# A change to a kernel

A Trainium2 kernel in raw Bass. Each change is traced through the code before it is run; then its result is given, and at the end why.

## The inputs

From the reference program:

~~~python
kernel_name = 'mk_gnn_preln_d2_gnn_r8_4cfd62'
~~~

The reference program's inputs, by name, type and shape:

~~~text
x: float32 [6250, 128]
src: int32 [200000]
dst: int32 [200000]
edge_attr_64: float32 [200000, 64]
edge_weight: float32 [200000]
L0_gnn_We1: float32 [64, 128]
L0_gnn_be1: float32 [128]
L0_gnn_We2: float32 [128, 128]
L0_gnn_be2: float32 [128]
L0_gnn_Wt: float32 [1, 128]
L0_gnn_bt: float32 [128]
L0_gnn_Wn1: float32 [256, 128]
L0_gnn_bn1: float32 [128]
L0_gnn_Wn2: float32 [128, 128]
L0_gnn_bn2: float32 [128]
L1_gnn_W1: float32 [128, 128]
L1_gnn_b1: float32 [128]
L1_gnn_W2: float32 [128, 128]
L1_gnn_b2: float32 [128]
~~~

## The kernel

This version passes the check below. Parts that the changes do not touch are left out, as marked.

~~~python
from contextlib import ExitStack
import concourse.bass as bass
from concourse import mybir
F32 = mybir.dt.float32
F32R = mybir.dt.float32r
BF16 = mybir.dt.bfloat16
F16 = mybir.dt.float16
I32 = mybir.dt.int32
ALU = mybir.AluOpType
ACT = mybir.ActivationFunctionType
AX = mybir.AxisListType
P = 128
D = 128
# ... lines 14 to 16 left out
EPS = 1e-5
NT = -(-N_NODES // P)
GT = 7
NG = NT // GT
N_PAD = NT * P
assert NG * GT == NT
TB = 4
BLK = TB * P
RING = 4
NPAIR = -(-N_EDGES // (2 * BLK * RING)) * RING
NBODY = NPAIR // RING
NB = 2 * NPAIR
NTILE = NB * TB
E_PAD = NTILE * P
W_LOG2 = 6
W = 1 << W_LOG2
ACC = N_PAD + W
NBP = 98
NBJ = NB // NBP
assert NBP * NBJ == NB
# ... lines 37 to 42 stand in the diff
CK = CW * TP
VTS = (6, 6, 4, 4)
VT1 = 4
VH = max(VTS) // 2
VH1 = VT1 // 2
CB = 12
LC = NBODY - 1
NW0 = RING * LC
NLB = NW0 // CB
NSTEP = NLB // 2
LBODY = 2 * NSTEP - 1
NWIN = NW0 + CB * NSTEP
# ... lines 55 to 57 left out
C_NODES = NWIN * CW
assert NLB * CB == NW0 and 2 * NSTEP == NLB and NWG * NH == NWIN and NH <= P and CK <= 512 and LBODY + 1 < NBODY
assert len(VTS) == RING
ROUND = 1.5 * 2.0 ** 23
VISIT = 2048
MAX_VISITS = -(-NTILE // min(min(VTS), VT1))
assert all(v % 2 == 0 for v in VTS + (VT1,)) and NTILE < VISIT and VISIT * (NTILE + 1) < 2 ** 24
SLOTS = ((), (), (0, 1, 2), (3, 4, 5), (6, 7), (), (8, 9), (10, 11))
assert sum(SLOTS, ()) == tuple(range(CB))
NP3 = 3
def gnn_program(nc, x, ea, ew, src, src_tiles, dst_tiles, dst_blocks, We1, be1, We2, be2, Wt, bt, Wn1, bn1, Wn2, bn2,
                W1, b1, W2, b2, out):
    ctx = ExitStack()
    with ctx:
        def sb(name, shape, dt=F32):
            return ctx.enter_context(nc.sbuf_tensor(name, shape, dt))
# ... lines 74 to 77 left out
        table0 = dram("table0", (N_PAD, D))
        table1 = dram("table1", (N_PAD, NP3 * D), BF16)
        base_d = dram("base_d", (NB,), I32)
        great_d = dram("great_d", (NB,), I32)
        tleast_d = dram("tleast_d", (NTILE,), I32)
        tgreat_d = dram("tgreat_d", (NTILE,), I32)
        win_d = dram("win_d", (NWIN,), I32)
        counts_d = dram("counts_d", (NW0, P, CSUM))
        xs = sb("xs", [P, NT, D])
        nodes = sb("nodes", [P, NT, D])
        acc = sb("acc", [P, 2, ACC])
        stats = sb("stats", [P, NT, 6])
        mean = sb("mean", [P, NT])
        half = sb("half", [P, NT])
        var = sb("var", [P, NT])
        rstd = sb("rstd", [P, NT])
        count_n = sb("count_n", [P, NT])
        shift = sb("shift", [P, NT])
        we1 = sb("we1", [P, D])
        we2 = sb("we2", [P, D])
        wn1a = sb("wn1a", [P, D])
        wn1b = sb("wn1b", [P, D])
        wn2 = sb("wn2", [P, D])
        w1 = sb("w1", [P, D])
        w2 = sb("w2", [P, D])
        cols = sb("cols", [P, 5])
        be1_c, be2_c, bt_c, b1_c, wt_c = (cols[:, i:i + 1] for i in range(5))
        bn1_r = sb("bn1_r", [P, D])
        bn2_r = sb("bn2_r", [P, D])
        b2_r = sb("b2_r", [P, D])
# ... lines 108 to 110 left out
        CROW = CB * CW
        VP = max(max(VTS), VT1)
        sizes = [EC, RING * BLK, RING * 2 * BLK, 2 * BLK]
        arena = sb("arena", [P, max(sum(sizes) + 2 * BLK + max(NTILE, 2 * CSUM),
                                    2 * (NTILE + VP) + CB * CSUM + VT1 * (P + CK) // 2)])
        assert CB * CSUM <= ACC
# ... lines 117 to 121 left out
        at = sum(sizes) + 2 * BLK
        src_i = arena[:, at:at + NTILE].bitcast(I32)
        count_stages = [arena[:, at + i * CSUM:at + (i + 1) * CSUM] for i in (0, 1)]
        KEYS = 2 * (NTILE + VP)
        nodes_flat = nodes[:, :, :].rearrange("p t d -> p (t d)")
        keys0, keys1 = nodes_flat[:, 0:KEYS], arena[:, 0:KEYS]
        (src_b0, key0), (src_b1, key1) = ([k[:, i * (NTILE + VP):(i + 1) * (NTILE + VP)] for i in range(2)]
# ... lines 129 to 134 left out
        src_t = nodes_flat[:, KEYS:KEYS + NTILE]
        assert KEYS + VH * (P + CK) <= NT * D
        at = KEYS
        own_sums = arena[:, at:at + CB * CSUM].rearrange("p (i a n) -> p i a n", i=CB, a=NT)
        dense_edges = arena[:, at:at + NTILE]
        at += CB * CSUM
        hot_src1, hot_key1 = one_hot_tiles(arena[:, at:], 2 * VH1)
        stored_sums = acc[:, 1, 0:CB * CSUM].rearrange("p (i a n) -> p i a n", i=CB, a=NT)
        dst_t = sb("dst_t", [P, NTILE], I32)
        least = sb("least", [NBP, NBJ], I32)
        great = sb("great", [NBP, NBJ], I32)
# ... lines 146 to 152 stand in the diff
        win_low = sb("win_low", [P, 1])
        win_n = sb("win_n", [P, 5])
        win_i = sb("win_i", [P, NWG], I32)
        win_row = sb("win_row", [1, NWIN], I32)
        win_off = sb("win_off", [P, NWIN])
        iota_b = sb("iota_b", [P, P], F16)
        iota_k = sb("iota_k", [P, CK], F16)
        zeros = sb("zeros", [1, CK], BF16)
        rel = sb("rel", [P, NTILE])
        idx = sb("idx", [P, RING, 2 * TB], I32)
        RROW = RING * 2 * TB * D
        big = sb("big", [P, RROW * NP3 // 2])
        assert RROW * NP3 // 2 == RROW + 2 * 2 * TB * D
        rows = big[:, 0:RROW].rearrange("p (u q t d) -> p u q t d", u=RING, q=2, t=TB)
# ... lines 167 to 173 stand in the diff
        half_at = RROW + 2 * TB * D - GT * D
# ... lines 175 to 181 stand in the diff
        meets, firsts = (nodes_flat[:, i * NTILE:(i + 1) * NTILE] for i in (2, 3))
        assert 4 * NTILE <= NT * D and NTILE == EC
        hot = sb("hot", [P, 2, 2, TB, W], F32R)
        hot_sum = sb("hot_sum", [P, 2, 2, W], F32R)
        hot1 = hot[:, 0, 0, :, :].rearrange("p t w -> p (t w)").bitcast(BF16).rearrange("p (q t w) -> p q t w", q=2, t=TB)
        BANK = 512
        ps = ctx.enter_context(nc.psum_tensor("ps", [P, 8 * BANK], F32))
        p_hid = [ps[:, q * BANK:(q + 1) * BANK] for q in (0, 1)]
# ... lines 190 to 197 left out
        p_turn, p_prod = ([ps[:, q * BANK:q * BANK + GT * D].rearrange("p (t d) -> p t d", t=GT) for q in pair]
                          for pair in ((0, 4), (2, 6)))
        ident = sb("ident", [P, P])
        x_loaded = [sem(f"x_loaded{g}") for g in range(NG)]
        params_loaded = sem("params_loaded")
        dst_loaded = sem("dst_loaded")
        dst_tiles_loaded = sem("dst_tiles_loaded")
        consts_made = sem("consts_made")
        base_made = sem("base_made")
        base_stored = sem("base_stored")
        base_loaded = sem("base_loaded")
        sweeps_made = sem("sweeps_made")
        dve_chain = sem("dve_chain")
        var_made = sem("var_made")
        root_made = sem("root_made")
        stats_made = sem("stats_made")
        normed = sem("normed")
# ... lines 215 to 218 left out
        xh_made = sem("xh_made")
        table0_stored = sem("table0_stored")
        table1_stored = [sem(f"table1_stored{s}") for s in (0, 1)]
# ... lines 222 to 224 left out
        gathered = [[sem(f"gathered{u}{q}") for q in (0, 1)] for u in range(RING)]
# ... lines 226 to 228 left out
        pairs_begun = sem("pairs_begun")
# ... lines 230 to 233 left out
        pre_made = sem("pre_made")
# ... lines 235 to 249 left out
        normed1 = sem("normed1")
        turned1 = sem("turned1")
        acc1_made = sem("acc1_made")
        idx1_loaded = [sem(f"idx1_loaded{u}") for u in range(RING)]
        gathered1 = [[sem(f"gathered1{u}{q}") for q in (0, 1)] for u in range(RING)]
        slot1_free = sem("slot1_free")
# ... lines 256 to 272 left out
        parts_first = sem("parts_first")
        left_made = sem("left_made")
        parts_second = sem("parts_second")
        parts_made = sem("parts_made")
# ... lines 277 to 283 left out
        def load_params(engine):
            return (engine.value_load(params[0:1, 0:1], min_val=1, max_val=MAX_SWEEPS),
                    engine.value_load(params[0:1, 1:2], min_val=0, max_val=NBODY - LBODY - 1),
                    engine.value_load(params[0:1, 2:3], min_val=LBODY + 1, max_val=MAX_SWEEPS * NBODY),
                    engine.value_load(params[0:1, 3:4], min_val=LBODY + 1, max_val=NBODY))
        def body_at(start, b):
            return nc.s_assert_within(start + b, 0, NBODY - 1,
                                      skip_runtime_bounds_check_because="b ends at NBODY - start")
        def early_group(b, u):
            return b + (u * LC - 1) if u else LC - b
        def load_sums(engine, at):
            engine.dma_start(stored_sums.rearrange("p i a n -> p i (a n)"),
                             counts_d[bass.ds(at, CB), :, :].rearrange("w p c -> p w c")).then_inc(sums_loaded, 16)
        def group(ap, g):
            return ap[:, bass.ds(g * GT, GT)]
        def acc_group(g, which=0):
            v = acc[:, which, 0:N_PAD].rearrange("f (p t) -> f t p", t=NT)
# ... lines 301 to 313 stand in the diff
                sp.dma_start(we1[q * K_EDGE:(q + 1) * K_EDGE, :], We1).then_inc(params_loaded, 16)
            with nc.allow_non_contiguous_dma(reason="five columns"):
                for i, b in enumerate((be1, be2, bt, b1, Wt.rearrange("a p -> (a p)"))):
                    sp.dma_start(cols[:, i:i + 1], b.rearrange("(p a) -> p a", a=1)).then_inc(params_loaded, 16)
# ... lines 318 to 337 stand in the diff
                if not first:
                    for q in (0, 1):
                        sp.wait_ge(gathered[u][q], b * (16 * TB))
                sp.dma_start(idx[:, u, :], src[bass.ds(pair, 1), :, :].rearrange("a p t -> p (a t)"))\
                  .then_inc(idx_loaded[u], 16)
                if not first:
                    sp.wait_ge(hid_mm, b * (2 * RING) + (2 * u + 2 - 2 * RING))
                sp.dma_start(ea_s[:, u, :], ea[bass.ds(pair, 1), :, :].rearrange("a p c -> p (a c)"))\
                  .then_inc(ea_loaded[u], 16)
                if not first:
                    sp.wait_ge(ef_made, b * (2 * RING) + (2 * u + 2 - 2 * RING))
                sp.dma_start(tw[:, u, :, :].rearrange("p q c -> p (q c)"), ew_v[bass.ds(pair, 1), :].to_broadcast([P, 2 * BLK]))\
# ... lines 350 to 355 stand in the diff
                sp.dma_start(t0[:, bass.ds(g * GT, GT), :], nodes[:, bass.ds(g * GT, GT), :]).then_inc(table0_stored, 16)
            sp.wait_ge(table0_stored, 16 * NG)
# ... lines 358 to 363 stand in the diff
            with sp.If(sweeps > 1):
                with sp.Fori(1, sweeps) as s:
                    with sp.Fori(0, NBODY) as b:
                        for u in range(RING):
                            load_pair(b, s * NBODY + b, u, False)
            sp.wait_ge(acc_added, sweeps * NB)
            sp.dma_start(count_n[:, :], acc[0:1, 1, 0:N_PAD].rearrange("a (p t) -> a p t", t=NT)).then_inc(counts_moved, 16)
# ... lines 371 to 374 left out
            for u in range(RING):
                pair = start * RING + u
                sp.dma_start(idx[:, u, :], src[bass.ds(pair, 1), :, :].rearrange("a p t -> p (a t)"))\
                  .then_inc(idx1_loaded[u], 16)
            t1 = table1.rearrange("(p t) d -> p t d", t=NT)
            for g in range(NG):
                sp.wait_ge(parts_made, g + 1)
                sp.dma_start(t1[:, g * GT:(g + 1) * GT, :], parts[:, g % 2].rearrange("p t i d -> p t (i d)"))\
                  .then_inc(table1_stored[g % 2], 16)
            def load_indices(b, u, done):
                for q in (0, 1):
                    sp.wait_ge(gathered1[u][q], done * (16 * TB))
                pair = body_at(start, b) * RING + u
                sp.dma_start(idx[:, u, :], src[bass.ds(pair, 1), :, :].rearrange("a p t -> p (a t)"))\
                  .then_inc(idx1_loaded[u], 16)
            with sp.Fori(1, NSTEP) as k:
# ... lines 391 to 393 left out
            with sp.Fori(LBODY, bodies) as b:
                for u in range(RING):
                    load_indices(b, u, b)
            with sp.If(sweeps > 1):
                body = sp.alloc_register("body")
                sp.reg_mov(body, bodies)
                with sp.Fori(1, sweeps) as s:
                    with sp.Fori(0, bodies) as b:
                        done = sp.snap(body, min_val=1, max_val=MAX_SWEEPS * NBODY)
# ... lines 403 to 405 left out
            ov = out.rearrange("p (t d) -> p t d", d=D)
            with sp.Fori(0, NG) as g:
                sp.wait_ge(out_made, g + 1)
                sp.dma_start(ov[:, bass.ds(g * GT, GT), :], xs[:, bass.ds(g * GT, GT), :]).then_inc(out_stored, 16)
            sp.wait_ge(out_stored, 16 * NG)
        @block.gpsimd
        def _(pool):
            pool.memset(ident[:, :], 0.0).then_inc(consts_made, 1)
            pool.memset(ones[:, :].bitcast(F32), 1.0).then_inc(consts_made, 1)
            pool.iota(iota_s[:, :], pattern=[[1, W]], base=0, channel_multiplier=0,
                      allow_small_or_imprecise_dtypes=True).then_inc(consts_made, 1)
            for to, pattern, base, step in ((iota_b, [[1, P]], 0, 0), (iota_k, [[1, CK]], 0, 0),
                                            (blk_up, [[1, NB]], 1, 0),
                                            (win_low, [[0, 1]], 0, CW), (win_off, [[CK, NWIN]], 0, 0)):
                pool.iota(to[:, :], pattern=pattern, base=base, channel_multiplier=step,
                          allow_small_or_imprecise_dtypes=True).then_inc(consts_made, 1)
            pool.memset(zeros[:, :], 0.0).then_inc(consts_made, 1)
            pool.wait_ge(consts_made, 9)
            pool.affine_select(out=ident[:, :], in_=ident[:, :], compare_op=ALU.not_equal, fill=1.0,
                               base=0, pattern=[[-1, P]], channel_multiplier=1).then_inc(consts_made, 1)
# ... lines 426 to 435 stand in the diff
                        bass.IndirectOffsetOnAxis(ap=idx[:, u, at:at + 1], axis=0))\
                        .then_inc(landed[u][q], 16)
# ... lines 438 to 443 stand in the diff
                return rows1[:, u, q, t].rearrange("p i d -> p (i d)")
            pool.wait_ge(table0_stored, 16 * NG)
# ... lines 446 to 479 stand in the diff
                act.wait_ge(var_made, which)
                act.activation(var[:, :], var[:, :], ACT.Sqrt).then_inc(root_made, 1)
            root(1)
            act.wait_ge(stats_made, 1)
            for g in range(NG):
                if g >= 2:
                    act.wait_ge(turned, g - 1)
                    act.wait_ge(xh_made, g - 1)
                for t in range(g * GT, (g + 1) * GT):
                    i = act.activation(stages[g % 2][:, t - g * GT, :], xs[:, t, :], ACT.Relu,
                                       bias=shift[:, t:t + 1], scale=rstd[:, t:t + 1])
                i.then_inc(normed, 1)
            act.wait_ge(sweeps_made, 1)
            sweeps, start, total, bodies = load_params(act)
# ... lines 494 to 519 left out
            def store_counts(b, u):
# ... lines 521 to 523 left out
                act.activation(count_stages[u % 2].rearrange("p (a n) -> p n a", n=CW),
                               p_c0.rearrange("p (n a) -> p n a", a=TP)[:, :, 0:NT], ACT.Copy).then_inc(c_moved, 1)
                act.wait_ge(c_moved, n + 2)
                act.dma_start(counts_d[bass.ds(early_group(b, u), 1), :, :].rearrange("a p c -> p (a c)"), count_stages[u % 2])\
                   .then_inc(c_stored[u % 2], 16)
            def sweep(s, counted):
                for u in range(RING):
                    pair_step(s * NBODY, u, u)
                if counted:
                    pass_entries()
                if counted:
                    for b in range(1, NBODY):
# ... lines 536 to 538 left out
                else:
                    with act.Fori(1, NBODY) as b:
                        for u in range(RING):
                            pair_step(s * NBODY + b, u, RING)
                message(s * NB + (NB - 4), 0)
                message(s * NB + (NB - 2), 1)
            act.wait_ge(params_loaded, 16 * N_PARAMS)
            for i in (0, 1):
                act.sem_inc(c_stored[i], 16)
            sweep(0, True)
            with act.If(sweeps > 1):
                with act.Fori(1, sweeps) as s:
                    sweep(s, False)
            act.wait_ge(acc_added, sweeps * NB)
            for g in range(NG):
                if g >= 2:
                    act.wait_ge(upd_mm, g - 1)
                act.activation(stages[g % 2], acc_group(g), ACT.Copy).then_inc(acc_staged, 1)
            root(2)
            act.wait_ge(stats_made, 2)
            act.wait_ge(keys_moved, 1)
            for g in range(NG):
                for u in range(GT):
                    t = g * GT + u
                    i = act.activation(nodes[:, t, :],
# ... lines 564 to 573 stand in the diff
                    act.activation(own_sums[:, i, :, :].rearrange("p a n -> p n a"),
                                   p_c[i % 2].rearrange("p (n a) -> p n a", a=TP)[:, :, 0:NT], ACT.Copy).then_inc(c_moved, 1)
            def step(k, last):
                act.wait_ge(rows_done, k * 3 + 1)
                load_sums(act, k * (2 * CB) + CB)
                move_counts(k, sum(SLOTS[:5], ()))
                if not last:
                    act.wait_ge(rows_done, k * 3 + 2)
# ... lines 582 to 588 left out
            with act.Fori(1, NSTEP - 1) as k:
                step(k, False)
            step(NSTEP - 1, True)
            for g in range(NG):
# ... lines 593 to 595 left out
                act.activation(stages[g % 2], p_turn[g % 2], ACT.Relu, bias=b1_c).then_inc(hid2_made, 1)
        @block.tensor
        def _(pe):
            pe.wait_ge(consts_made, 10)
            pe.wait_ge(params_loaded, 16 * N_PARAMS)
            for g in range(NG + 1):
                if g < NG:
                    pe.wait_ge(normed, g + 1)
                    if g >= 2:
                        pe.wait_ge(stage2_made, g - 1)
                    for u in range(GT):
                        i = pe.transpose(p_turn[g % 2][:, u, :], stages[g % 2][:, u, :], ident[:, :])
                    i.then_inc(turned, 1)
                m = g - 1
                if m >= 0:
# ... lines 611 to 613 left out
                    for u in range(GT):
                        i = pe.matmul(p_prod[m % 2][:, u, :], stages2[m % 2][:, u, :], wn1a[:, :], start=True, stop=True)
                    i.then_inc(prod_made, 1)
            pe.wait_ge(sweeps_made, 1)
            sweeps, start, total, bodies = load_params(pe)
            hot_f = hot[:, :, :, :, :].bitcast(F32)
            def hidden_products(b, u, n, first):
# ... lines 621 to 623 left out
                for q in (0, 1):
                    k = slice(q * K_EDGE, (q + 1) * K_EDGE)
# ... lines 626 to 703 left out
            pe.wait_ge(nodes_made, NG)
            pe.sem_inc(c_moved, 1)
# ... lines 706 to 717 left out
            for g in range(NG):
                pe.wait_ge(normed1, g + 1)
# ... lines 720 to 724 left out
            pe.wait_ge(acc1_made, NG)
            pe.sem_inc(slot1_free, RING)
            def sum_rows(b, u):
                n = b * (2 * RING) + 2 * u
                pe.wait_ge(hot1_made, n + 2)
                for q in (0, 1):
                    pe.wait_ge(gathered1[u][q], b * (16 * TB) + 16 * TB)
# ... lines 732 to 735 left out
                i.then_inc(slot1_free, 1)
# ... lines 737 to 750 left out
            pe.wait_ge(normed1, NG)
# ... lines 752 to 759 left out
            with pe.Fori(1, NSTEP) as k:
# ... lines 761 to 771 left out
            with pe.Fori(LBODY, total) as b:
                for u in range(RING):
                    sum_rows(b, u)
            pe.wait_ge(acc1_added, total * (2 * RING))
            pe.wait_ge(rows_added, 3 * NSTEP + 1)
            for g in range(NG + 1):
                if g < NG:
# ... lines 779 to 782 left out
                    pe.matmul(p_turn[g % 2][:, 4:GT, :], w1[:, :], h[:, 4:GT, :], start=True, stop=True)\
                      .then_inc(hid2_mm, 1)
                m = g - 1
                if m >= 0:
# ... lines 787 to 789 left out
                    for u in range(GT):
                        i = pe.matmul(p_prod[m % 2][:, u, :], stages[m % 2][:, u, :], w2[:, :], start=True, stop=True)
                    i.then_inc(out_mm, 1)
        @block.vector
        def _(dve):
            step = [0]
            def chain(instruction):
                step[0] += 1
                return instruction.then_inc(dve_chain, 1)
# ... lines 799 to 804 stand in the diff
            chain(dve.tensor_reduce(tgreat[:, :, :], by_tile, AX.X, ALU.max))
# ... lines 806 to 866 stand in the diff
                    dve.tensor_copy(stages2[g % 2], p_turn[g % 2]).then_inc(stage2_made, 1)
                m = g - 1
                if m >= 0:
# ... lines 870 to 875 stand in the diff
            chain(dve.tensor_copy(p_iota, iota_s[:, :]))
            def first_windows():
                chain(dve.tensor_copy(base_now[:, :], base_all[0:1, :]))
                chain(dve.tensor_tensor(rel[:, :].rearrange("p (n t) -> p n t", t=TB),
                                        dst_t[:, :].rearrange("p (n t) -> p n t", t=TB),
                                        base_all[:, :].rearrange("p (n a) -> p n a", a=1).to_broadcast([P, NB, TB]),
                                        ALU.subtract))
                settle()
                chain(dve.memset(rel[:, FULL_TILES + (TAIL > 0):NTILE], -float(2 * N_PAD)))
                if TAIL:
                    chain(dve.memset(rel[TAIL:P, FULL_TILES:FULL_TILES + 1], -float(2 * N_PAD)))
                settle()
            def next_windows(done, n):
                dve.tensor_scalar(rel[:, :], rel[:, :], float(W), None, ALU.subtract).then_inc(done, 1)
                dve.tensor_scalar(base_now[:, :], base_now[:, :], W, N_PAD, ALU.add, ALU.min).then_inc(done, 1)
                dve.wait_ge(done, n * 2 + 2)
                dve.sem_inc(windows_moved, 1)
            iota_t, iota1_t = (p_iota.rearrange("p (a w) -> p a w", a=1).to_broadcast([P, n, W]) for n in (2 * TB, TB))
            def one_hot(to, iota, b, u, q):
                at = b * (RING * 2 * TB) + (2 * u + q) * TB
                r = rel[:, bass.ds(at, TB)].rearrange("p (t a) -> p t a", a=1).to_broadcast([P, TB, W])
                return dve.tensor_tensor(to[:, q, :, :], iota, r, ALU.is_equal)
            dve.wait_ge(dst_tiles_loaded, 16)
# ... lines 899 to 901 left out
            def window_base(blk):
                return dve.value_load(base_now[0:1, bass.ds(blk, 1)], min_val=0, max_val=N_PAD)
            def add_sums(total, blk, pairs):
                starts = [window_base(blk + q) for q in (0, 1)]
                dve.wait_ge(agg_mm, pairs)
                for q, at in enumerate(starts):
                    to = acc[:, :, bass.ds(at, W)]
                    dve.wait_ge(acc_added, total + q)
                    dve.tensor_tensor(to, p_agg[:, q, :, :], to, ALU.add).then_inc(acc_added, 1)
            def messages(n, s, b, u):
                dve.wait_ge(pre_mm, n + 2)
                for q in (0, 1):
                    dve.wait_ge(gathered[u][q], (s * NBODY + b) * (16 * TB) + 16 * TB)
                dve.tensor_tensor(msg[:, u % 2, :, :, :].rearrange("p q t d -> p (q t d)"), p_pre2,
                                  rows[:, u, :, :, :].rearrange("p q t d -> p (q t d)"), ALU.add).then_inc(pre_made, 2)
            def pair_hots0(b, u):
                at = b * (RING * 2 * TB) + 2 * u * TB
                r = rel[:, bass.ds(at, 2 * TB)].rearrange("p (t a) -> p t a", a=1).to_broadcast([P, 2 * TB, W])
                dve.tensor_tensor(hot[:, u % 2, :, :, :].rearrange("p q t w -> p (q t) w"), iota_t, r, ALU.is_equal)\
                   .then_inc(hot_made, 2)
            def sum_hots(n, m):
                dve.wait_ge(hot_made, n + 2)
                with nc.allow_low_precision("sums of four zeros and ones"):
                    dve.tensor_reduce(hot_sum[:, m, :, :], hot[:, m, :, :, :].rearrange("p q t w -> p q w t"), AX.X, ALU.add)\
# ... lines 926 to 941 left out
            def window_hots(entry, hots, keys, src_b, key, tiles, half):
                win, first, visits = entry
                with dve.Fori(0, visits) as v:
                    at = nc.s_assert_within(first + v * tiles, 0, NTILE - 1,
# ... lines 946 to 992 left out
            def window_entries(h):
                w = slice(0, NH)
                low, high, first, last, n = (win_n[w, i:i + 1] for i in range(5))
# ... lines 996 to 1018 left out
                dve.tensor_tensor(win_i[w, h:h + 1], n, first, ALU.add).then_inc(win_made, 1)
            def sweep(s, counted):
# ... lines 1021 to 1027 left out
                if counted:
                    for b in range(1, NBODY):
                        for u in range(RING):
                            pair_step(s, b, u, RING, True)
                else:
                    with dve.Fori(1, NBODY) as b:
                        for u in range(RING):
                            pair_step(s, b, u, RING)
                messages(s * NB + (NB - 4), s, NBODY - 1, RING - 2)
                add_sums(s * NB + (NB - 6), NB - 6, s * NPAIR + (NPAIR - 2))
                pair_hots0(NBODY - 1, RING - 2)
                sum_hots(s * NB + (NB - 4), 0)
                messages(s * NB + (NB - 2), s, NBODY - 1, RING - 1)
                add_sums(s * NB + (NB - 4), NB - 4, s * NPAIR + (NPAIR - 1))
                pair_hots0(NBODY - 1, RING - 1)
                sum_hots(s * NB + (NB - 2), 1)
                add_sums(s * NB + (NB - 2), NB - 2, s * NPAIR + NPAIR)
                dve.wait_ge(acc_added, s * NB + NB)
            dve.wait_ge(tile_ends_loaded, 32)
            dve.wait_ge(tile_up_made, 1)
            dve.sem_inc(c_hot_free, 2)
            sweep(0, True)
            with dve.If(sweeps > 1):
                with dve.Fori(1, sweeps) as s:
# ... lines 1052 to 1054 left out
            def add_bias(g):
                for t in range(g * GT, (g + 1) * GT):
                    i = dve.scalar_tensor_tensor(out=xs[:, t, :], in0=bn2_r[:, :], scalar=count_n[:, t:t + 1],
                                                 in1=xs[:, t, :], op0=ALU.mult, op1=ALU.add)
                i.then_inc(x1_chain, 1)
            add_bias(0)
            for g in range(NG):
                x_g = xs[:, g * GT:(g + 1) * GT, :]
                dve.wait_ge(upd_mm, g + 1)
                dve.wait_ge(x1_chain, g + 1)
                dve.tensor_tensor(x_g, x_g, p_prod[g % 2], ALU.add).then_inc(x1_made, 1)
                if g < NG - 1:
                    add_bias(g + 1)
                dve.wait_ge(x1_made, g + 1)
                for t in range(g * GT, (g + 1) * GT):
                    i = dve.bn_stats(stats[:, t, :], xs[:, t, :])
                i.then_inc(x1_stats, 1)
# ... lines 1072 to 1088 stand in the diff
            chain(dve.tensor_copy(p_iota, iota_s[:, :]))
            settle()
            dve.wait_ge(acc1_made, NG)
            def add_sums1(starts, added, total, pairs):
                dve.wait_ge(rows_added, added)
                dve.wait_ge(slot1_free, pairs + RING)
                for q, at in enumerate(starts):
                    to = acc[:, 0, bass.ds(at, W)]
                    dve.wait_ge(acc1_added, total + q)
                    dve.tensor_tensor(to, p_agg[:, q, 0, :], to, ALU.add).then_inc(acc1_added, 1)
# ... lines 1099 to 1108 left out
            dve.sem_inc(rows_added, 1)
            def add_rows(p_rows, done, at, blocks):
                dve.wait_ge(rows_done, done + 1)
                dve.wait_ge(acc1_added, blocks)
                to = acc[:, 0, bass.ds(at, CROW)]
                dve.tensor_tensor(to, p_rows, to, ALU.add).then_inc(rows_added, 1)
# ... lines 1115 to 1118 left out
            def slot(k, b, u, windows, added):
                at = body_at(start, b)
                pair_hots(at, u)
                starts = pair_bases(at, u)
# ... lines 1123 to 1129 left out
            with dve.Fori(1, NSTEP) as k:
# ... lines 1131 to 1161 left out
            for g in range(NG):
                x_g, y = xs[:, g * GT:(g + 1) * GT, :], stages2[g % 2]
                dve.wait_ge(out_mm, g + 1)
                dve.tensor_tensor(y, p_prod[g % 2], b2_g, ALU.add).then_inc(out_chain, 1)
# ... lines 1166 to 1183 left out
        "dst_tiles": dst.reshape(NTILE, P).T,
# ... lines 1185 to 1199 left out
~~~

## The check

Each version is built for the chip and then run in the instruction-level simulator with its race detector on. The run must end, and the outputs must be finite and agree with the reference within bounds. A version can fail by a data race, a semaphore race, a deadlock, NaN or inf, wrong values, a read of memory that it has not written, or a refusal by the build. The simulator fills memory that was never written with NaN and refuses most reads of bytes that still belong to an earlier tile. The race detector takes semaphore waits and drains, with what follows from them, as order. Queue order serves between TensorE's matmuls and transposes, except in the row-tile case below; on another engine it does not order a compute instruction's write after an earlier compute instruction's read, whatever the distance. It also counts as data races, when nothing orders them, two engines on one PSUM bank and 32-partition quadrant, reads included; two matmuls from different row tiles of one tiling mode into one bank and quadrant; and two Pool instructions in which different Q7 cores both read or both write the same 16 partitions, the cores being counted from each operand's start partition. A wait on an engine's compute instruction covers its earlier compute instructions. Most reads of SBUF or PSUM bytes last written under another tensor's name are refused, padding included.

## Change 1, to the kernel above

~~~diff
--- before.py
+++ after.py
@@ -37,6 +37,7 @@
 MAX_SWEEPS = N_PAD // W + 1
 FULL_TILES = N_EDGES // P
 TAIL = N_EDGES % P
+EDGE_TILES = FULL_TILES + (TAIL > 0)
 assert TAIL in (0, 32, 64, 96)
 CW = 10
 TP = NT + NT % 2
@@ -146,7 +147,7 @@
         base_all = sb("base_all", [P, NB], I32)
         base_now = sb("base_now", [1, NB], I32)
         great_all = sb("great_all", [P, NB], I32)
-        params = sb("params", [1, 4], I32)
+        params = sb("params", [1, 5], I32)
         blk_up = sb("blk_up", [1, NB])
         tleast = sb("tleast", [NBP, NBJ, TB], I32)
         tgreat = sb("tgreat", [NBP, NBJ, TB], I32)
@@ -167,7 +168,7 @@
         msg = big[:, RROW:RROW + 2 * 2 * TB * D].rearrange("p (m q t d) -> p m q t d", m=2, q=2, t=TB)
         rows1 = big[:, :].bitcast(BF16).rearrange("p (u q t i d) -> p u q t i d", u=RING, q=2, t=TB, i=NP3)
         parts = big[:, 0:2 * GT * D * NP3 // 2].bitcast(BF16).rearrange("p (s t i d) -> p s t i d", s=2, t=GT, i=NP3)
-        left = big[:, GT * D * NP3:GT * D * NP3 + GT * D].rearrange("p (t d) -> p t d", t=GT)
+        lefts = [big[:, i * GT * D:(i + 1) * GT * D].rearrange("p (t d) -> p t d", t=GT) for i in (NP3, NP3 + 1)]
         ef = sb("ef", [P, 2, BLK])
         efs = [ef, arena[:, sum(sizes):sum(sizes) + 2 * BLK].rearrange("p (q c) -> p q c", q=2)]
         assert RING % 2 == 0
@@ -175,7 +176,7 @@
         stages, stages2 = ([a[:, 0:GT * D].rearrange("p (t d) -> p t d", t=GT) for a in pair] for pair in (
             (big[:, RROW + 2 * TB * D:], big[:, half_at:]),
             (ef[:, :, :].rearrange("p q c -> p (q c)"), big[:, half_at - GT * D:])))
-        assert NBJ * BLK + 2 * NB <= half_at - GT * D and GT * D * (NP3 + 1) <= RROW + 2 * TB * D
+        assert NBJ * BLK + 2 * NB <= half_at - GT * D and GT * D * (NP3 + 2) <= 2 * (RROW + 2 * TB * D)
         dst_b = big[0:NBP, 0:NBJ * BLK].bitcast(I32).rearrange("p (j c) -> p j c", j=NBJ)
         cand_row, span_row = big[0:1, NBJ * BLK:NBJ * BLK + NB], big[0:1, NBJ * BLK + NB:NBJ * BLK + 2 * NB].bitcast(I32)
         tleast_all, tgreat_all = (nodes_flat[:, i * NTILE:(i + 1) * NTILE].bitcast(I32) for i in (0, 1))
@@ -301,13 +302,12 @@
             return v[:, bass.ds(g * GT, GT), :]
         @block.sync
         def _(sp):
-            sp.dma_start(dst_b, dst_blocks).then_inc(dst_loaded, 16)
             for g in range(NG):
                 sp.dma_start(xs[:, g * GT:(g + 1) * GT, :],
                              x[:, g * GT * D:(g + 1) * GT * D].rearrange("p (t d) -> p t d", d=D))\
                   .then_inc(x_loaded[g], 16)
-                if g == 0:
-                    sp.dma_start(dst_t[:, :], dst_tiles).then_inc(dst_tiles_loaded, 16)
+            sp.dma_start(dst_b, dst_blocks).then_inc(dst_loaded, 16)
+            sp.dma_start(dst_t[:, :], dst_tiles).then_inc(dst_tiles_loaded, 16)
             for to, of in ((wn1a, Wn1[0:D, :]), (wn1b, Wn1[D:2 * D, :]), (we2, We2), (wn2, Wn2), (w1, W1), (w2, W2)):
                 sp.dma_start(to[:, :], of).then_inc(params_loaded, 16)
             for q in (0, 1):
@@ -318,20 +318,6 @@
             for to, b in ((bn1_r, bn1), (bn2_r, bn2), (b2_r, b2)):
                 sp.dma_start(to[:, :], b.rearrange("(a d) -> a d", a=1).to_broadcast([P, D])).then_inc(params_loaded, 16)
             sp.dma_start(src_i, src_tiles).then_inc(src_loaded, 16)
-            sp.wait_ge(base_made, 2)
-            sp.dma_start(base_d.rearrange("(p j) -> p j", j=NBJ), least[:, :]).then_inc(base_stored, 16)
-            sp.dma_start(great_d.rearrange("(p j) -> p j", j=NBJ), great[:, :]).then_inc(base_stored, 16)
-            sp.dma_start(tleast_d.rearrange("(p j) -> p j", p=NBP), tleast[:, :, :].rearrange("p j t -> p (j t)"))\
-              .then_inc(base_stored, 16)
-            sp.dma_start(tgreat_d.rearrange("(p j) -> p j", p=NBP), tgreat[:, :, :].rearrange("p j t -> p (j t)"))\
-              .then_inc(base_stored, 16)
-            sp.wait_ge(base_stored, 64)
-            one_row = base_d.rearrange("(a n) -> a n", a=1)
-            great_one = great_d.rearrange("(a n) -> a n", a=1)
-            sp.dma_start(great_all[:, :], great_one.to_broadcast([P, NB])).then_inc(base_loaded, 16)
-            sp.dma_start(base_all[:, :], one_row.to_broadcast([P, NB])).then_inc(base_loaded, 16)
-            sp.wait_ge(sweeps_made, 1)
-            sweeps, start, total, bodies = load_params(sp)
             ew_v = ew.rearrange("p c -> (p c)").rearrange("(n c) -> n c", c=2 * BLK)
             def load_pair(at, b, u, first):
                 pair = at * RING + u
@@ -350,6 +336,18 @@
                   .then_inc(ew_loaded[u], 16)
             for u in range(RING):
                 load_pair(0, 0, u, True)
+            sp.wait_ge(base_made, 2)
+            sp.dma_start(base_d.rearrange("(p j) -> p j", j=NBJ), least[:, :]).then_inc(base_stored, 16)
+            sp.dma_start(great_d.rearrange("(p j) -> p j", j=NBJ), great[:, :]).then_inc(base_stored, 16)
+            sp.dma_start(tleast_d.rearrange("(p j) -> p j", p=NBP), tleast[:, :, :].rearrange("p j t -> p (j t)"))\
+              .then_inc(base_stored, 16)
+            sp.dma_start(tgreat_d.rearrange("(p j) -> p j", p=NBP), tgreat[:, :, :].rearrange("p j t -> p (j t)"))\
+              .then_inc(base_stored, 16)
+            sp.wait_ge(base_stored, 64)
+            one_row = base_d.rearrange("(a n) -> a n", a=1)
+            great_one = great_d.rearrange("(a n) -> a n", a=1)
+            sp.dma_start(great_all[:, :], great_one.to_broadcast([P, NB])).then_inc(base_loaded, 16)
+            sp.dma_start(base_all[:, :], one_row.to_broadcast([P, NB])).then_inc(base_loaded, 16)
             t0 = table0.rearrange("(p t) d -> p t d", t=NT)
             with sp.Fori(0, NG) as g:
                 sp.wait_ge(nodes_made, g + 1)
@@ -358,6 +356,8 @@
             for to, of in ((tleast_all, tleast_d), (tgreat_all, tgreat_d)):
                 sp.dma_start(to[0:NH, :], of.rearrange("(a n) -> a n", a=1).to_broadcast([NH, NTILE]))\
                   .then_inc(tile_ends_loaded, 16)
+            sp.wait_ge(sweeps_made, 1)
+            sweeps, start, total, bodies = load_params(sp)
             for b in range(1, NBODY):
                 for u in range(RING):
                     load_pair(b, b, u, False)
@@ -426,10 +426,12 @@
             pool.iota(tile_up, pattern=[[1, NTILE]], base=1, channel_multiplier=0,
                       allow_small_or_imprecise_dtypes=True).then_inc(tile_up_made, 1)
             pool.memset(acc[:, :, :], 0.0).then_inc(acc_zeroed, 1)
-            pool.wait_ge(sweeps_made, 1)
-            sweeps, start, total, bodies = load_params(pool)
-            def gather_block(table, to, u, q, landed):
-                for t in range(TB):
+            for g in range(NG):
+                x_g = xs[:, g * GT:(g + 1) * GT, :]
+                pool.wait_ge(normed, g + 1)
+                pool.tensor_tensor(x_g, x_g, stages[g % 2], ALU.add).then_inc(xh_made, 1)
+            def gather_block(table, to, u, q, landed, n=TB):
+                for t in range(n):
                     at = q * TB + t
                     pool.indirect_dma_start(
                         to(u, q, t), None, table,
@@ -438,6 +440,10 @@
             def gather_pair(table, to, u, landed):
                 for q in (0, 1):
                     gather_block(table, to, u, q, landed)
+            def gather_rest(table, to, u, q, landed):
+                n = max(0, min(TB, EDGE_TILES - (NTILE - (2 - q) * TB)))
+                gather_block(table, to, u, q, landed, n)
+                pool.sem_inc(landed[u][q], 16 * (TB - n))
             def to_rows(u, q, t):
                 return rows[:, u, q, t, :]
             def to_rows1(u, q, t):
@@ -446,34 +452,52 @@
             for u in range(RING):
                 pool.wait_ge(idx_loaded[u], 16)
                 gather_pair(table0, to_rows, u, gathered)
-            def gather_body(b):
+            def gather_body(b, last=False):
                 for u in range(RING):
                     pool.wait_ge(pre_made, b * (2 * RING) + (2 * u + 2 - 2 * RING))
                     pool.wait_ge(idx_loaded[u], b * 16 + 16)
                     pool.wait_ge(ef_mm, b * (2 * RING) + 2 * u)
                     pool.sem_inc(pairs_begun, 1)
-                    gather_block(table0, to_rows, u, 0, gathered)
+                    gather = gather_rest if last and u == RING - 1 else gather_block
+                    gather(table0, to_rows, u, 0, gathered)
                     pool.wait_ge(agg_mm, b * RING + (u - 2))
                     pool.sem_inc(pairs_begun, 1)
-                    gather_block(table0, to_rows, u, 1, gathered)
+                    gather(table0, to_rows, u, 1, gathered)
             for b in range(1, NBODY):
-                gather_body(b)
+                gather_body(b, b == NBODY - 1)
+            pool.wait_ge(sweeps_made, 1)
+            sweeps, start, total, bodies = load_params(pool)
             with pool.If(sweeps > 1):
                 with pool.Fori(NBODY, sweeps * NBODY) as b:
                     gather_body(b)
             pool.wait_ge(counts_moved, 16)
             pool.tensor_copy(keys1, keys0).then_inc(keys_moved, 1)
-            for g in range(NG):
-                pool.wait_ge(left_made, g + 1)
-                pool.tensor_copy(parts[:, g % 2, :, 1, :], left).then_inc(parts_second, 1)
+            for g in range(NG + 1):
+                if g < NG:
+                    pool.wait_ge(normed1, g + 1)
+                    if g >= 2:
+                        pool.wait_ge(table1_stored[g % 2], 16 * (g // 2))
+                    pool.tensor_copy(parts[:, g % 2, :, 0, :], nodes[:, g * GT:(g + 1) * GT, :]).then_inc(parts_first, 1)
+                if g >= 1:
+                    pool.wait_ge(left_made, g)
+                    pool.tensor_copy(parts[:, (g - 1) % 2, :, 1, :], lefts[(g - 1) % 2]).then_inc(parts_second, 1)
             for s in (0, 1):
                 pool.wait_ge(table1_stored[s], 16 * ((NG + 1 - s) // 2))
-            with pool.Fori(0, total) as b:
-                for u in range(RING):
+            def gather_body1(b, pairs):
+                for u in range(pairs):
                     pool.wait_ge(slot1_free, b * RING + u + 1)
                     pool.wait_ge(idx1_loaded[u], b * 16 + 16)
                     pool.sem_inc(pairs_begun, 1)
                     gather_pair(table1, to_rows1, u, gathered1)
+            last = pool.value_load(params[0:1, 4:5], min_val=LBODY, max_val=MAX_SWEEPS * NBODY)
+            with pool.Fori(0, last) as b:
+                gather_body1(b, RING)
+            gather_body1(last, RING - 1)
+            pool.wait_ge(slot1_free, last * RING + RING)
+            pool.wait_ge(idx1_loaded[RING - 1], last * 16 + 16)
+            pool.sem_inc(pairs_begun, 1)
+            for q in (0, 1):
+                gather_rest(table1, to_rows1, RING - 1, q, gathered1)
         @block.scalar
         def _(act):
             def root(which):
@@ -564,10 +588,6 @@
                                        xs[:, t, :], ACT.Relu,
                                        bias=shift[:, t:t + 1], scale=rstd[:, t:t + 1])
                 i.then_inc(normed1, 1)
-                act.wait_ge(normed1, g + 1)
-                if g >= 2:
-                    act.wait_ge(table1_stored[g % 2], 16 * (g // 2))
-                act.activation(parts[:, g % 2, :, 0, :], nodes[:, g * GT:(g + 1) * GT, :], ACT.Copy).then_inc(parts_first, 1)
             def move_counts(k, which):
                 for i in which:
                     act.wait_ge(c_built, k * CB + (NW0 + i + 1))
@@ -799,6 +819,34 @@
             def settle():
                 dve.wait_ge(dve_chain, step[0])
             chain(dve.memset(stats[:, :, :], 0.0))
+            def layer_norm_scales(which):
+                m_even, s_even, m_odd, s_odd = (stats[:, :, i] for i in (1, 2, 4, 5))
+                chain(dve.tensor_tensor(mean[:, :], m_even, m_odd, ALU.add))
+                chain(dve.tensor_tensor(half[:, :], m_even, m_odd, ALU.subtract))
+                chain(dve.tensor_tensor(var[:, :], s_even, s_odd, ALU.add))
+                settle()
+                chain(dve.tensor_scalar(mean[:, :], mean[:, :], 0.5, None, ALU.mult))
+                chain(dve.tensor_scalar(half[:, :], half[:, :], 0.5, None, ALU.mult))
+                settle()
+                chain(dve.tensor_tensor(half[:, :], half[:, :], half[:, :], ALU.mult))
+                settle()
+                chain(dve.scalar_tensor_tensor(out=var[:, :], in0=var[:, :], scalar=1.0 / D, in1=half[:, :],
+                                               op0=ALU.mult, op1=ALU.add))
+                settle()
+                dve.tensor_scalar(var[:, :], var[:, :], EPS, None, ALU.add).then_inc(var_made, 1)
+                dve.wait_ge(root_made, which)
+                chain(dve.reciprocal(rstd[:, :], var[:, :]))
+                settle()
+                dve.scalar_tensor_tensor(out=shift[:, :], in0=mean[:, :], scalar=-1.0, in1=rstd[:, :],
+                                         op0=ALU.mult, op1=ALU.mult).then_inc(stats_made, 1)
+            settle()
+            for g in range(NG):
+                dve.wait_ge(x_loaded[g], 16)
+                for t in range(g * GT, (g + 1) * GT):
+                    i = dve.bn_stats(stats[:, t, :], xs[:, t, :])
+            chain(i)
+            settle()
+            layer_norm_scales(1)
             dve.wait_ge(dst_loaded, 16)
             by_tile = dst_b.rearrange("p j (t c) -> p j t c", t=TB)
             chain(dve.tensor_reduce(tleast[:, :, :], by_tile, AX.X, ALU.min))
@@ -806,61 +854,34 @@
             settle()
             chain(dve.tensor_reduce(least[:, :], tleast[:, :, :], AX.X, ALU.min))
             dve.tensor_reduce(great[:, :], tgreat[:, :, :], AX.X, ALU.max).then_inc(base_made, 2)
-            def layer_norm_scales(which):
-                m_even, s_even, m_odd, s_odd = (stats[:, :, i] for i in (1, 2, 4, 5))
-                chain(dve.tensor_tensor(mean[:, :], m_even, m_odd, ALU.add))
-                chain(dve.tensor_tensor(half[:, :], m_even, m_odd, ALU.subtract))
-                chain(dve.tensor_tensor(var[:, :], s_even, s_odd, ALU.add))
-                settle()
-                chain(dve.tensor_scalar(mean[:, :], mean[:, :], 0.5, None, ALU.mult))
-                chain(dve.tensor_scalar(half[:, :], half[:, :], 0.5, None, ALU.mult))
-                settle()
-                chain(dve.tensor_tensor(half[:, :], half[:, :], half[:, :], ALU.mult))
-                settle()
-                chain(dve.scalar_tensor_tensor(out=var[:, :], in0=var[:, :], scalar=1.0 / D, in1=half[:, :],
-                                               op0=ALU.mult, op1=ALU.add))
-                settle()
-                dve.tensor_scalar(var[:, :], var[:, :], EPS, None, ALU.add).then_inc(var_made, 1)
-                dve.wait_ge(root_made, which)
-                chain(dve.reciprocal(rstd[:, :], var[:, :]))
-                settle()
-                dve.scalar_tensor_tensor(out=shift[:, :], in0=mean[:, :], scalar=-1.0, in1=rstd[:, :],
-                                         op0=ALU.mult, op1=ALU.mult).then_inc(stats_made, 1)
-            for g in range(NG):
-                dve.wait_ge(x_loaded[g], 16)
-                for t in range(g * GT, (g + 1) * GT):
-                    i = dve.bn_stats(stats[:, t, :], xs[:, t, :])
-            chain(i)
-            settle()
-            layer_norm_scales(1)
-            dve.wait_ge(base_loaded, 32)
-            dve.wait_ge(consts_made, 10)
-            chain(dve.tensor_tensor(span_row, great_all[0:1, :], base_all[0:1, :], ALU.subtract))
-            chain(dve.tensor_scalar(cand_row, great_all[0:1, :], float(C_NODES), 1024.0, ALU.is_lt, ALU.mult))
-            settle()
-            chain(dve.tensor_tensor(cand_row, cand_row, blk_up[0:1, :], ALU.add))
-            chain(dve.tensor_reduce(params[:, 0:1], span_row, AX.X, ALU.max))
-            settle()
-            chain(dve.tensor_scalar(cand_row, cand_row, 1.0, None, ALU.subtract))
-            chain(dve.tensor_scalar(params[:, 0:1], params[:, 0:1], W_LOG2, None, ALU.logical_shift_right))
-            settle()
-            chain(dve.tensor_reduce(params[:, 1:2], cand_row, AX.X, ALU.min))
-            chain(dve.tensor_scalar(params[:, 0:1], params[:, 0:1], 1, None, ALU.add))
-            settle()
-            chain(dve.tensor_scalar(params[:, 1:2], params[:, 1:2], 3, None, ALU.logical_shift_right))
-            settle()
-            chain(dve.tensor_scalar(params[:, 1:2], params[:, 1:2], NBODY - LBODY - 1, None, ALU.min))
-            settle()
-            chain(dve.tensor_scalar(params[:, 3:4], params[:, 1:2], -1, NBODY, ALU.mult, ALU.add))
-            settle()
-            dve.tensor_tensor(params[:, 2:3], params[:, 3:4], params[:, 0:1], ALU.mult).then_inc(sweeps_made, 1)
             dve.wait_ge(params_loaded, 16 * N_PARAMS)
+            def sweep_params():
+                dve.wait_ge(base_loaded, 32)
+                dve.wait_ge(consts_made, 10)
+                chain(dve.tensor_tensor(span_row, great_all[0:1, :], base_all[0:1, :], ALU.subtract))
+                chain(dve.tensor_scalar(cand_row, great_all[0:1, :], float(C_NODES), 1024.0, ALU.is_lt, ALU.mult))
+                settle()
+                chain(dve.tensor_tensor(cand_row, cand_row, blk_up[0:1, :], ALU.add))
+                chain(dve.tensor_reduce(params[:, 0:1], span_row, AX.X, ALU.max))
+                settle()
+                chain(dve.tensor_scalar(cand_row, cand_row, 1.0, None, ALU.subtract))
+                chain(dve.tensor_scalar(params[:, 0:1], params[:, 0:1], W_LOG2, None, ALU.logical_shift_right))
+                settle()
+                chain(dve.tensor_reduce(params[:, 1:2], cand_row, AX.X, ALU.min))
+                chain(dve.tensor_scalar(params[:, 0:1], params[:, 0:1], 1, None, ALU.add))
+                settle()
+                chain(dve.tensor_scalar(params[:, 1:2], params[:, 1:2], 3, None, ALU.logical_shift_right))
+                settle()
+                chain(dve.tensor_scalar(params[:, 1:2], params[:, 1:2], NBODY - LBODY - 1, None, ALU.min))
+                settle()
+                chain(dve.tensor_scalar(params[:, 3:4], params[:, 1:2], -1, NBODY, ALU.mult, ALU.add))
+                settle()
+                chain(dve.tensor_tensor(params[:, 2:3], params[:, 3:4], params[:, 0:1], ALU.mult))
+                settle()
+                dve.tensor_scalar(params[:, 4:5], params[:, 2:3], 1, None, ALU.subtract).then_inc(sweeps_made, 1)
             bn1_g = bn1_r[:, :].rearrange("p (a d) -> p a d", a=1).to_broadcast([P, GT, D])
             for g in range(NG + 1):
                 if g < NG:
-                    x_g = xs[:, g * GT:(g + 1) * GT, :]
-                    dve.wait_ge(normed, g + 1)
-                    dve.tensor_tensor(x_g, x_g, stages[g % 2], ALU.add).then_inc(xh_made, 1)
                     dve.wait_ge(turned, g + 1)
                     if g >= 2:
                         dve.wait_ge(prod_made, g - 1)
@@ -870,6 +891,8 @@
                     dve.wait_ge(prod_made, m + 1)
                     dve.tensor_tensor(nodes[:, m * GT:(m + 1) * GT, :], p_prod[m % 2], bn1_g, ALU.add)\
                        .then_inc(nodes_made, 1)
+                if g == NG - 2:
+                    sweep_params()
             dve.wait_ge(sweeps_made, 1)
             sweeps, start, total, bodies = load_params(dve)
             dve.wait_ge(nodes_made, NG)
@@ -1072,17 +1095,21 @@
             dve.wait_ge(x1_stats, NG)
             layer_norm_scales(2)
             first_windows()
+            for g in range(NG + 1):
+                if g < NG:
+                    dve.wait_ge(parts_first, g + 1)
+                    if g >= 2:
+                        dve.wait_ge(parts_made, g - 1)
+                    dve.tensor_tensor(lefts[g % 2], nodes[:, g * GT:(g + 1) * GT, :], parts[:, g % 2, :, 0, :], ALU.subtract)\
+                       .then_inc(left_made, 1)
+                m = g - 1
+                if m >= 0:
+                    dve.wait_ge(parts_second, m + 1)
+                    dve.tensor_tensor(parts[:, m % 2, :, 2, :], lefts[m % 2], parts[:, m % 2, :, 1, :], ALU.subtract)\
+                       .then_inc(parts_made, 1)
             for g in range(NG):
-                dve.wait_ge(parts_first, g + 1)
-                if g:
-                    dve.wait_ge(parts_made, g)
-                dve.tensor_tensor(left, nodes[:, g * GT:(g + 1) * GT, :], parts[:, g % 2, :, 0, :], ALU.subtract)\
-                   .then_inc(left_made, 1)
                 dve.wait_ge(turned1, g + 1)
                 dve.tensor_copy(acc_group(g), p_turn[g % 2]).then_inc(acc1_made, 1)
-                dve.wait_ge(parts_second, g + 1)
-                dve.tensor_tensor(parts[:, g % 2, :, 2, :], left, parts[:, g % 2, :, 1, :], ALU.subtract)\
-                   .then_inc(parts_made, 1)
             chain(dve.tensor_scalar(dense_edges, dst_t[:, :], float(C_NODES), -float(2 * N_PAD), ALU.is_lt, ALU.mult))
             settle()
             chain(dve.tensor_tensor(rel[:, :], rel[:, :], dense_edges, ALU.add))
~~~

### Trace

1. The hunks in order.
- `EDGE_TILES` is new, and `params` grows to five columns.
- `lefts` replaces `left` in `big`, with a changed assert.
- SP reorders the x and dst loads, moves the first four `load_pair` calls ahead of the base exchange, and moves `load_params` later.
- Pool takes over the `xh_made` additions. It gains `gather_rest`, the `parts[...,0]` copies (`parts_first`) and a split last body in the second gather.
- ACT loses its parts copies and a `table1_stored` wait.
- DVE does the layer norm first and runs `sweep_params` at `g == NG - 2`. It pipelines `lefts` and moves the `acc1_made` copies into their own loop.

2. Sizes. RROW = 4·2·4·128 = 4096, GT·D = 896 and `half_at` = 4224. `stages[0]` is big[5120:6016], `stages[1]` is [4224:5120] and `stages2[1]` is [3328:4224]. `parts` is [0:2688] and `lefts` are [2688:3584] and [3584:4480]. The new assert compares 4480 with 10240. It is loose, but 4480 also fits below 5120. The constraints CK ≤ 512 and 4·NTILE ≤ NT·D fit NT = 49, NG = 7, NB = 392, NTILE = 1568 and NBODY = 49.

3. Does `lefts[1]` overwrite `stages[1]` or `stages2[1]` while in use? PE reads `stages` for the update. DVE passed `dve.wait_ge(upd_mm, g + 1)` for every g before `layer_norm_scales(2)`, so those reads ended. The next users are the rows1 gathers. Pool waits for both `table1_stored` totals, which follow `parts_made` NG, the last reader of `lefts`. Closed.

4. The parts pipeline. At g=0 Pool waits `normed1` 1, and ACT issued that after `stats_made` 2, so `big` is free of messages. Pool makes `parts_first` 1, then goes to g=1 and makes 2, then waits `left_made` 1. DVE g=0 makes `left_made` 1. DVE g=1 makes 2 and then waits `parts_second` 1. At g=2 Pool needs `table1_stored[0]` 16, which follows `parts_made` 1, made by DVE at g=1, m=0. DVE g=2 waits `parts_made` 1 before rewriting `lefts[0]`. That instruction waited `parts_second` 1, so Pool's read has also ended. The last trip, g=7, has only m=6 and both engines reach count 7. No cycle appears.

5. The `acc1_made` copies now follow all parts. PE may be held after two groups of `p_turn`, but Pool and the parts loop need only `normed1`, which ACT issues without waiting for PE. Both p_turn buffers keep their `turned1` wait. The removed ACT wait on `table1_stored` guarded the parts write, and that wait moved to Pool with the write.

6. Is `sweep_params` free of clobbers? `cand_row` and `span_row` end at 2048 + 784 = 2832, below `stages2[1]` at 3328. Gathers into `rows` wait `table0_stored` 16·NG, hence `nodes_made` 7, which DVE issues after `sweep_params` at g=5. Its input `base_loaded` needs `base_made` 2, issued before the loop. SP waits on that before its `nodes_made` loop, so there is no cycle. `params[:, 4:5]` is written after a settle and carries `sweeps_made`, which covers the earlier columns. The other engines call `load_params` after that wait.

7. Early `load_pair(0, 0, u, True)` writes `idx`, `ea_s` and `tw`. The `ea_s` and `tw` offsets in the arena are in left-out lines, but `src_i` lies past `sum(sizes) + 2 * BLK`, and `dst_b`, `cand_row`, `span_row` and `stages` lie in `big`. No printed early user of those regions appears.

8. `gather_rest` with about 1563 edge tiles. For q=0, 1563 − 1560 = 3, so three gathers and an increment of 16. For q=1 the count is clamped to 0, with an increment of 64. The sum is 64 in each case. Can an increment satisfy an older wait? For b=48, u=3, Pool first waits `pre_made` 384, which follows DVE's wait on 48·64, and `idx_loaded` 784, which follows SP's wait on 48·64. The wait of 49·64 needs every gather. Closed. The ungathered slots hold body 47's finite rows, and `rel` is −2·N_PAD there, so their one-hot columns are zero.

9. The second gather. `last` = total − 1 ≥ LBODY, so every slot was filled before. Bodies 0..last−1 run in the loop, then u=0..2 of `last`, then u=3. The wait `slot1_free` ≥ 4·last + 4 follows the initial increment of 4 plus all sums through body last−1. Since each sweep ends at NBODY−1, body `last` holds the padding, whose `rel` only falls with more sweeps. SP's `gathered1` wait of last·64 precedes its index load, which Pool waits for. Closed.

10. The Pool addition `x_g + stages` needs `normed` g+1, and ACT rewrites a stage only after `turned` and `xh_made` g−1. SBUF operands are legal on Pool. Who orders the last two additions before later DVE accesses? DVE writes `msg` at big[4096:6144], over both stages, and `add_bias(0)` later updates `xs`. Formerly DVE's own waits covered these. Now no printed DVE wait names `xh_made`.

11. Before `msg`, DVE waits `gathered[u][q]`, incremented by indirect DMAs that Pool starts after all seven additions. These are Pool instructions whose descriptors the Q7 cores build. The check says a wait on an engine's compute instruction covers its earlier compute instructions, and that reading closes both `msg` and `xs`. The Trainium skill's GPSIMD reference warns that Pool instructions are not a barrier between Q7 cores, so the cover by a DMA completion is the weak place. Lines 1052 to 1054 and 899 to 901 could hold a further wait and are left out.

12. Moving bn_stats ahead of the dst reductions is guarded by `x_loaded[g]` and the settle after the memset. The dropped DVE wait on `normed` served only the moved addition, and `turned` follows `normed` on PE.

13. Weighing. Counts, overlaps and stale rows close. The riskiest new access is the Pool addition on `xs` and `stages` before DVE's `msg` write. The line that orders it is `dve.wait_ge(gathered[u][q], ...)`, through Pool's order. The forecast is a pass, with a data race there as the alternative.

Verdict before the run: it passes the check (chance of passing: 66 in 100).

### Result

The version failed with a data race.

~~~text
RaceCondition: Single-core race (core 0)
WRITE(big) without proper synchronization with prior op READ(big) which is Pool instruction #23, but this WRITE is only synchronized with Pool instructions through #22.
Prior Instruction I-1899 :  PL TensorTensor wait:S[normed]>=6 out=[dt.float32@xs_set+4480:[[6272, 128], [1, 896]]] in=[dt.float32@xs_set+4480:[[6272, 128], [1, 896]], dt.float32@big_set+4224:[[6144, 128], [1, 896]]] op=AluOpType.add  update:S[xh_made]++1
Current Instruction I-27304 : DVE TensorTensor out=[dt.float32@big_set+4096:[[6144, 128], [1, 1024]]] in=[dt.float32@ps_set+2560:[[4096, 128], [1, 1024]], dt.float32@big_set:[[6144, 128], [1, 1024]]] op=AluOpType.add  update:S[pre_made]+=2
~~~

## Trying a fix

Steps 10 and 11 name this access. Pool instruction #23, at `normed` 6, is the g=5 addition reading `stages[1]` at `big` 4224; `msg` starts at 4096. The DMA completions `gathered` do not cover it, so DVE needs its own `xh_made` wait, which also protects `xs`.

~~~diff
--- before.py
+++ after.py
@@ -897,4 +897,5 @@
             sweeps, start, total, bodies = load_params(dve)
             dve.wait_ge(nodes_made, NG)
+            dve.wait_ge(xh_made, NG)
             chain(dve.tensor_copy(p_iota, iota_s[:, :]))
             def first_windows():
~~~

All seven Pool additions increment `xh_made`, so a wait for NG orders every read of `stages` and write of `xs` before `messages` and `add_bias`. They need only `normed`, whose waits are met by then, so no cycle forms. Pool's later `lefts` reads and `parts` writes are closed through `parts_second`. The remaining risk is a second fault hidden so far, likely in the new second gather, the reordered parts work or an early load over left-out arena lines. Chance of passing: 77 in 100.

The patched version stopped with an error in the simulator.

~~~text
RuntimeError: Attempt to update semaphore #146 gathered30 but it's being used by a software dma
~~~

### A second try, on top of the first

The first fault is gone: the DVE wait on `xh_made` ended the race, and one that it hid now shows. `gathered30` is `gathered[3][0]`. In the last body `gather_rest` issues 3 gathers there, as EDGE_TILES of about 1563 less 1560 is 3, each Pool software DMA adding 16; then `pool.sem_inc(landed[u][q], 16 * (TB - n))` adds 16. The simulator refuses an engine's update of a semaphore that software DMAs use. The same line would update `gathered[3][1]` and both `gathered1[3]` semaphores. The waits of DVE, PE and SP count 64 per block, so the missing increments must come from software DMAs. A gather of 16 partitions for each skipped tile supplies them, under the same slot guards, without rewriting the waits.

~~~diff
--- before.py
+++ after.py
@@ -432,9 +432,10 @@
                 pool.tensor_tensor(x_g, x_g, stages[g % 2], ALU.add).then_inc(xh_made, 1)
             def gather_block(table, to, u, q, landed, n=TB):
-                for t in range(n):
+                for t in range(TB):
                     at = q * TB + t
+                    p = P if t < n else 16
                     pool.indirect_dma_start(
-                        to(u, q, t), None, table,
-                        bass.IndirectOffsetOnAxis(ap=idx[:, u, at:at + 1], axis=0))\
+                        to(u, q, t)[0:p, :], None, table,
+                        bass.IndirectOffsetOnAxis(ap=idx[0:p, u, at:at + 1], axis=0))\
                         .then_inc(landed[u][q], 16)
             def gather_pair(table, to, u, landed):
@@ -444,5 +445,4 @@
                 n = max(0, min(TB, EDGE_TILES - (NTILE - (2 - q) * TB)))
                 gather_block(table, to, u, q, landed, n)
-                pool.sem_inc(landed[u][q], 16 * (TB - n))
             def to_rows(u, q, t):
                 return rows[:, u, q, t, :]
~~~

Every block again makes four DMA increments of 16, so each total of 64 holds and no engine touches these semaphores. The short gathers use the padding's indices, which the kernel before the change also gathered, and write slots already guarded. The other 112 partitions keep finite older rows under zero one-hot columns. Risks are a build refusal of the 16-partition gather, or a further hidden fault in the second layer, whose new code may not yet have run. Chance of passing: 77 in 100.

The patched version passed the check.

The run confirms both patches together, in the simulator only; the patched version was not run on a chip. They cure both faults. Each tile that was to be skipped still gets a gather, of 16 partitions instead of 128, so the skipping in the last body is kept only in part. The cause's "as EDGE_TILES of about 1563 less 1560 is 3" guesses at left-out lines; the patch holds for any `n`. No further place to mend shows.

## Why change 1 failed

The completion of an indirect DMA that Pool issued does not count as completion of a Pool compute instruction issued earlier that Pool had neither waited for nor drained. The race report bears this out. ACT's last `act.wait_ge(xh_made, g - 1)`, at g=6, asks for 5, and that order reaches DVE through `normed` and `turned`; the additions of g=5 and g=6 had no waiter.

The earlier kernel ran these additions on DVE, where `dve.wait_ge(nodes_made, NG)` waited on a later DVE instruction and so covered them.

The second rule comes from the simulator's refusal: an engine may not update a semaphore that software DMAs are using. Before the change every block issued four gathers, so their own increments made up each total.

Whether a chip keeps the first order is not shown here; the Trainium skill's GPSIMD reference says that consecutive Pool instructions are no barrier between the Q7 cores. Seven table stores and the gathers lie between, so whether harm would appear is unclear.

The trace in hindsight. Step 11 went wrong. It closed the pair of step 10 by stretching "A wait on an engine's compute instruction covers its earlier compute instructions" to a semaphore raised by a DMA's landing. That was assumed, although the step cited the warning against it. Step 13 repeated the error by naming that wait as the ordering line. Following `xh_made` to its last waiter would have decided it.

Step 8 added up the increments and asked whether one could satisfy an older wait, but not who may raise the semaphore. There `pool.sem_inc(landed[u][q], 16 * (TB - n))` mixes an engine's update with those of software DMAs, which the second run refused. Its figure of about 1563 edge tiles stands in no printed line; its balance of 64 per block holds for any clamped `n`, and so does that of the patched version.

To carry over. When compute moves from one engine to Pool, list who waits on its completion semaphore, or on that of a later Pool compute instruction, up to the last trip, and do not let a wait on a later Pool-issued DMA stand in for it unless Pool itself has waited for that compute or drained before issuing the DMA. When DMAs are skipped, check not only that the count still adds up but also who is allowed to raise their semaphore.
